# A change to a kernel

A Trainium2 kernel in raw Bass. Each change is traced through the code before it is run; then its result is given, and at the end why.

## The inputs

The reference program's inputs, by name, type and shape:

~~~text
L0_attn_x: float32 [16, 256, 128]
L0_attn_W_qkv: float32 [384, 128]
L0_attn_W_o: float32 [128, 128]
L0_ffn_ln1_g: float32 [128]
L0_ffn_ln1_b: float32 [128]
L0_ffn_ln2_g: float32 [128]
L0_ffn_ln2_b: float32 [128]
L0_ffn_wq: float32 [128, 128]
L0_ffn_bq: float32 [128]
L0_ffn_wk: float32 [128, 128]
L0_ffn_bk: float32 [128]
L0_ffn_wv: float32 [128, 128]
L0_ffn_bv: float32 [128]
L0_ffn_wo: float32 [128, 128]
L0_ffn_bo: float32 [128]
L0_ffn_gate_w: float32 [128, 8]
L0_ffn_gate_b: float32 [8]
L0_ffn_w1: float32 [8, 128, 512]
L0_ffn_b1: float32 [8, 512]
L0_ffn_w2: float32 [8, 512, 128]
L0_ffn_b2: float32 [8, 128]
L1_attn_Wqkv: float32 [384, 128]
L1_attn_bqkv: float32 [384]
L1_attn_Wout: float32 [128, 128]
L1_attn_bout: float32 [128]
L1_ffn_gate_W: float32 [8, 128]
L1_ffn_w1_e: float32 [8, 128, 512]
L1_ffn_w3_e: float32 [8, 128, 512]
L1_ffn_w2_e: float32 [8, 512, 128]
L1_ffn_w1_s: float32 [8, 128, 64]
L1_ffn_w3_s: float32 [8, 128, 64]
L1_ffn_w2_s: float32 [8, 64, 128]
~~~

## The kernel

This version passes the check below. Parts that the changes do not touch are left out, as marked.

~~~python
from contextlib import ExitStack
import concourse.bass as bass
from concourse import mybir
F32 = mybir.dt.float32
BF16 = mybir.dt.bfloat16
I32 = mybir.dt.int32
U16 = mybir.dt.uint16
ALU = mybir.AluOpType
ACT = mybir.ActivationFunctionType
AX = mybir.AxisListType.X
P = 128
SEQS, SEQ, D = 16, 256, 128
TILES = SEQS * SEQ // P
# ... lines 14 to 17 left out
EXPERTS, FF = 8, 512
CHUNKS = FF // P
GROUPS = 4
REGION = SEQS * SEQ + P
SPARE = EXPERTS * REGION
SHARED = SPARE + EXPERTS * P
SLOTS = SHARED + SEQS * SEQ
W0 = 2 * FF
W1 = 3 * FF
B0 = FF + D
# ... lines 28 to 31 left out
SHARED_BLOCKS = (0, TILES)
BLOCKS = tuple(SHARED_BLOCKS[n] + (n + 1) * TILES + EXPERTS - 1 for n in range(2))
# ... lines 34 to 42 left out
    def __init__(self, sem, per, passed=None):
        self.sem, self.per, self.passed = sem, per, passed
    def after(self, b, k=None):
        return b * self.per + (self.per if k is None else k)
# ... lines 47 to 51 left out
class Kind:
    def __init__(self, name):
# ... lines 54 to 59 left out
        self.at = [0, self.queries[0][1]]
        self.width = sum(n for _, n in self.queries)
# ... lines 62 to 67 left out
def allocate(nc, ctx, t):
    c = Chip()
    def sb(name, shape, dt):
        return ctx.enter_context(nc.sbuf_tensor(name, shape, dt))
    c.X = sb("X", [P, TILES, D], F32)
    c.A = sb("A", [P, TILES, D], F32)
# ... lines 74 to 79 left out
    c.wqkv = sb("wqkv", [P, 3, 3 * D], F32)
    c.wo = sb("wo", [P, 3, D], F32)
# ... lines 82 to 88 left out
    c.run = sb("run", [P, EXPERTS], F32)
    c.table = sb("table", [P, 2, TILES + 72], I32)
    c.padrow = sb("padrow", [P, EXPERTS], I32)
    c.zero = sb("zero", [P, D], F32)
    c.b0 = sb("b0", [P, EXPERTS * B0], BF16)
    c.three = sb("three", [P, P], BF16)
    c.ps = ctx.enter_context(nc.psum_tensor("ps", [P, 8, 512], F32))
    c.rows = nc.dram_tensor("rows", (SLOTS, D), F32).ap()
    c.outs = nc.dram_tensor("outs", (BLOCKS[1] * P, D), F32).ap()
    c.parts = nc.dram_tensor("parts", (DEEP, 2, 3, 2, HD, PAIRS * SEQ), BF16).ap()
    c.q = sb("q", [P, DEEP, PAIRS, SEQ], BF16)
    c.k = sb("k", [P, DEEP, 2, PAIRS, SEQ], BF16)
    c.v = sb("v", [P, DEEP, 2, HEADS, 32], F32)
    c.w = sb("w", [P, (EXPERTS + 1) * W1], F32)
    c.weights = ctx.enter_context(nc.semaphore("weights"))
    return c
def load_phase(nc, c, t):
    with ExitStack() as ctx:
        def sb(name, shape, dt):
# ... lines 108 to 113 stand in the diff
        part = sb("bias_part", [EXPERTS, 3, B0], BF16)
        block = ctx.enter_context(nc.Block())
        loads = [(c.X[:, :, :], t["x"].rearrange("(n p) d -> p n d", p=P)), (raw[:, :], t["b0"]),
                 (c.bc[:, :], t["bc"]), (c.col[:, :], t["col"]), (c.wqkv[:, :, :], t["wqkv"]),
                 (c.wo[:, :, :], t["wo"]), (c.gw[:, :, :], t["gw"]), (c.idf[:, :], t["idf"]),
                 (c.idb[:, :].bitcast(U16), t["idb"]),
                 (c.tri[:, :].bitcast(U16), t["tri"]), (c.mask[:, :].bitcast(U16), t["mask"])]
        @block.sync
        def _(sp):
# ... lines 123 to 129 stand in the diff
            for n in range(3):
                sp.dma_start(c.b0[n:n + 1, :].rearrange("a (e n) -> a e n", e=EXPERTS),
# ... lines 132 to 145 stand in the diff
            nc.vector.memset(c.ones[:, :], 1.0).then_inc(zeroed, 1)
            dve.wait_ge(zeroed, 1)
            nc.vector.memset(c.three[0:3, :], 1.0)
            nc.vector.memset(c.v[:, :, :, :, HD:HD + 1], 1.0)
            dve.wait_ge(loaded, 16 * len(loads))
            nc.vector.tensor_copy(c.run[:, :], c.bc[:, REGB:REGB + EXPERTS])
            steps = [(part[:, 0, :], None), (rest[:, 0, :], (raw, part[:, 0, :])), (part[:, 1, :], rest[:, 0, :]),
                     (rest[:, 1, :], (rest[:, 0, :], part[:, 1, :])), (part[:, 2, :], rest[:, 1, :])]
            for n, (dst, src) in enumerate(steps):
                if n:
                    dve.wait_ge(split, n)
                if src is None:
                    ins = nc.vector.tensor_copy(dst, raw[:, :])
                elif isinstance(src, tuple):
                    ins = nc.vector.tensor_tensor(dst, src[0][:, :], src[1], ALU.subtract)
                else:
                    ins = nc.vector.tensor_copy(dst, src)
                ins.then_inc(split, 1)
def run_pipeline(eng, body, last, lead=4):
# ... lines 165 to 169 left out
    for i in range(SEQS, last + 1):
        body(i, i % DEEP)
def live(b):
    return not isinstance(b, int) or 0 <= b < SEQS
# ... lines 174 to 184 left out
class Phase:
    def __init__(self, nc, ctx, n):
        self.nc, self.ctx, self.n = nc, ctx, n
        self.sems = []
        ctx.callback(self.close)
        self.passed = self.semaphore("waits_passed")
# ... lines 191 to 193 left out
    def semaphore(self, name):
        self.sems.append(self.nc.alloc_semaphore(f"{name}_{self.n}"))
        return self.sems[-1]
    def sb(self, name, shape, dt=F32):
        return self.ctx.enter_context(self.nc.sbuf_tensor(f"{name}_{self.n}", shape, dt))
    def count(self, name, per):
        return Count(self.semaphore(name), per, self.passed)
    def chain(self, name, per):
        return Chain(self.semaphore(name), per, self.passed)
def spread(ap, n, at):
    return ap.unsqueeze(at).broadcast_to([*ap.shape[:at], n, *ap.shape[at:]])
class Front:
    def __init__(self, ph, c, terms, twice, attn_bias):
# ... lines 207 to 210 left out
        else:
            self.y = ph.sb("y_in", [P, DEEP, max(terms, 1), 2, D])
# ... lines 213 to 216 left out
        self.n = ph.sb("n", [P, 2, D])
# ... lines 218 to 225 left out
    def gather(self, nc, pool, b, r):
# ... lines 227 to 234 left out
        nc.gpsimd.tensor_copy(self.idx[:, r, :, :], c.posn[:, bass.ds(b * 2, 2), :]).then_inc(self.idx_copied.sem, 1)
        pool.wait_ge(self.idx_copied.sem, self.idx_copied.after(b))
        stand_apart(pool, self.idx_copied, b)
        for k in range(min(self.terms, 2)):
            for t in range(2):
                nc.gpsimd.indirect_dma_start(
                    out=self.y[:, r, k, t, :], out_offset=None, in_=self.outs,
                    in_offset=bass.IndirectOffsetOnAxis(ap=self.idx[:, r, t, k:k + 1], axis=0),
                ).then_inc(self.y_landed.sem, 16)
        if self.terms == 3:
            src = c.outs[bass.ds(b * (2 * P), 2 * P), :].rearrange("(t p) d -> p t d", t=2)
            pool.dma_start(self.y[:, r, 2, :, :], src).then_inc(self.y_landed.sem, 16)
    def combine(self, nc, dve, b, r):
# ... lines 248 to 250 left out
        x = c.X[:, bass.ds(b * 2, 2), :]
# ... lines 252 to 258 left out
        if self.terms == 3:
            for k in range(2):
                for t in range(2):
                    xt = c.X[:, bass.ds(b * 2 + t, 1), :].rearrange("p a d -> p (a d)")
                    gate = c.gates[:, bass.ds(b * 2 + t, 1), k:k + 1].rearrange("p a d -> p (a d)")
# ... lines 264 to 269 left out
        for t in range(2):
            ins = nc.vector.bn_stats(self.stats[:, t, :], c.X[:, bass.ds(b * 2 + t, 1), :].rearrange("p a d -> p (a d)"))
# ... lines 272 to 300 left out
    def normalise(self, nc, dve, b, out=None):
# ... lines 302 to 305 left out
        for t in range(2):
            x = self.c.X[:, bass.ds(b * 2 + t, 1), :].rearrange("p a d -> p (a d)")
            mean = self.mv[:, t, 0:1]
            if self.twice:
                a = self.c.A[:, bass.ds(b * 2 + t, 1), :].rearrange("p a d -> p (a d)")
# ... lines 311 to 313 left out
        for t in range(2):
            x = self.c.X[:, bass.ds(b * 2 + t, 1), :].rearrange("p a d -> p (a d)")
# ... lines 316 to 318 left out
    def add_bo(self, nc, pool, b):
# ... lines 320 to 323 left out
        a = self.c.A[:, bass.ds(b * 2, 2), :]
        nc.gpsimd.tensor_tensor(a, a, spread(self.c.bc[:, BO:BO + D], 2, 1), ALU.add).then_inc(self.a_bo.sem, 1)
class Route:
    def __init__(self, ph, c, layer):
        self.c, self.layer, self.k = c, layer, layer + 1
        E = EXPERTS
        self.rows = ph.sb("rows", [P, DEEP, 2, D])
# ... lines 331 to 337 left out
        self.both = ph.sb("both", [P, DEEP, 2, E], BF16) if layer else self.best
        self.ex, self.sum = ph.sb("ex", [P, DEEP, 2, E]), ph.sb("sum", [P, 2])
        self.others = ph.sb("others", [P, 2, E])
        self.place, self.slot = ph.sb("place", [P, 2, E]), ph.sb("slot", [P, 2, 2])
        self.placed, self.at_next = ph.sb("placed", [P, 2, 2, E]), ph.sb("at_next", [P, 2, E])
        self.over_sum, self.ex_next = ph.sb("over_sum", [P, 2]), ph.sb("ex_next", [P, 2])
        self.choice_parts, self.slot_parts = (7, 5) if layer else (3, 4)
# ... lines 345 to 350 left out
        self.choose = ph.chain("choose", 13 if layer else 6)
        self.ex_done = ph.count("ex_done", 1)
        self.counted = ph.count("counted", 1)
        self.slots = ph.chain("slots", 7 if layer else 5)
# ... lines 355 to 382 left out
    def normalise(self, nc, dve, b, r, src):
# ... lines 384 to 386 left out
        if begun(b - 2):
            dve.wait_ge(self.scattered.sem, self.scattered.after(b - 2))
            if self.layer:
                dve.wait_ge(self.shared_out.sem, self.shared_out.after(b - 2))
        for t in range(2):
            ins = nc.vector.tensor_scalar(self.rows[:, r, t, :], src(t), self.mv[:, t, 0:1], self.rs[:, 1, t:t + 1],
                                          ALU.subtract, ALU.mult)
        ins.then_inc(self.rows_ready.sem, 1)
    def transpose(self, nc, pe, b, r, bank):
        pe.wait_ge(self.rows_ready.sem, self.rows_ready.after(b))
        for t in range(2):
            ins = nc.tensor.transpose(bank[:, t * P:(t + 1) * P], self.rows[:, r, t, :], self.c.idf[:, :])
        ins.then_inc(self.hT_done.sem, 1)
    def take_hT(self, nc, act, b, bank):
# ... lines 401 to 403 left out
        if self.layer:
# ... lines 405 to 409 left out
    def logits(self, nc, pe, b, bank):
        pe.wait_ge(self.hT_taken.sem, self.hT_taken.after(b))
        for t in range(2):
            ins = nc.tensor.matmul(bank[:, t * EXPERTS:(t + 1) * EXPERTS], self.hT[:, t * P:(t + 1) * P],
                                   self.c.gw[:, self.layer, :], start=True, stop=True)
        ins.then_inc(self.logits_done.sem, 1)
    def choices(self, nc, dve, b, r, bank, part):
        if not live(b) or not 0 <= part < self.choice_parts:
            return
        c, ch, E = self.c, self.choose, EXPERTS
# ... lines 420 to 423 left out
        if part == 0:
# ... lines 425 to 427 left out
            if self.layer:
# ... lines 429 to 435 left out
        if part in (1, 4):
            src, mx = (self.l, self.mx) if part == 1 else (self.others, self.mx2)
            if part == 1 and self.layer:
# ... lines 439 to 455 left out
    def gate_exp(self, nc, act, b, r):
        if not self.layer or not live(b):
# ... lines 458 to 461 left out
        E, c, m = EXPERTS, self.c, self.both[:, r, :, :]
# ... lines 463 to 469 left out
    def take_slots(self, nc, dve, b, r, bank, part):
        if not live(b) or not 0 <= part < self.slot_parts:
            return
        c, ch, E = self.c, self.slots, EXPERTS
        chosen = (self.best[:, r, :, :], self.next[:, r, :, :])[:self.k]
        if part == 0:
            dve.wait_ge(self.counted.sem, self.counted.after(b))
            ch.begin()
            ch.step(nc.vector.tensor_tensor(self.place[:, :, :], bank[:, 0:2 * E].rearrange("p (t e) -> p t e", t=2),
                                            spread(c.run[:, :], 2, 1), ALU.add))
            dve.wait_ge(ch.sem, ch.so_far(b))
            ch.step(nc.vector.tensor_tensor(c.run[:, :], bank[:, 2 * E:3 * E], c.run[:, :], ALU.add))
# ... lines 482 to 487 left out
        if part == 2:
            if self.layer:
# ... lines 490 to 492 left out
            for k in range(self.k):
                ins = nc.vector.reduce_sum(self.slot[:, :, k], self.placed[:, k, :, :], AX)
            ch.step(ins)
        if part == 3 and self.layer:
# ... lines 497 to 499 left out
            gates = c.gates[:, bass.ds(b * 2, 2), :]
# ... lines 501 to 503 left out
        if part == self.slot_parts - 1:
            for k in range(self.k):
                nc.vector.tensor_copy(c.chosen[:, k, bass.ds(b * 2, 2), :], chosen[k])
            ch.step(nc.vector.tensor_copy(c.slots[:, bass.ds(b * 2, 2), 0:self.k], self.slot[:, :, 0:self.k]))
            ch.end()
    def scatter(self, nc, pool, b, r):
# ... lines 510 to 517 left out
        nc.gpsimd.tensor_copy(self.idx[:, :, :], c.slots[:, bass.ds(b * 2, 2), :]).then_inc(self.idx_copied.sem, 1)
        pool.wait_ge(self.idx_copied.sem, self.idx_copied.after(b))
        stand_apart(pool, self.idx_copied, b)
        for k in range(self.k):
            for t in range(2):
                nc.gpsimd.indirect_dma_start(
                    out=c.rows[:, :], out_offset=bass.IndirectOffsetOnAxis(ap=self.idx[:, t, k:k + 1], axis=0),
                    in_=self.rows[:, r, t, :], in_offset=None).then_inc(self.scattered.sem, 16)
    def scatter_shared(self, nc, sp, b, r):
# ... lines 527 to 531 left out
        dst = self.c.rows[bass.ds(b * (2 * P) + SHARED, 2 * P), :].rearrange("(t p) d -> p t d", t=2)
        sp.dma_start(dst, self.rows[:, r, :, :]).then_inc(self.shared_out.sem, 16)
def attention_phase(nc, c, t, n, kind, terms, layer):
    with ExitStack() as ctx:
        ph = Phase(nc, ctx, n)
        which = {"full": 0, "causal": 1, "band": 2}[kind.name]
        biased = not kind.causal
        f = Front(ph, c, terms, kind.full, biased)
        rt = Route(ph, c, layer) if layer is not None else None
        nT = ph.sb("nT", [P, 2 * P])
        qk = ph.sb("qk", [P, 2, SEQ])
        rest = ph.sb("rest", [P, 1, 2, SEQ])
        part = ph.sb("part", [P, 3, 2, SEQ], BF16)
# ... lines 545 to 549 left out
        oT = ph.sb("oT", [P, GROUPS, SEQ])
        den, rden = ph.sb("den", [P, 4, GROUPS]), ph.sb("rden", [P, 4, GROUPS])
        o = ph.sb("o", [P, 2, D])
        onT = ph.sb("onT", [P, 2 * P])
        a1 = ph.sb("a1", [P, 2, D])
        second_ps = [c.ps[:, 2 * s:2 * s + 2, :] for s in range(2)]
        first_ps = [c.ps[:, 4 + s, :] for s in range(2)]
        pv_ps, misc = c.ps[:, 6, :], c.ps[:, 7, :]
        misc16 = misc.bitcast(BF16)
        nT_done, nT_taken = ph.count("nT_done", 1), ph.count("nT_taken", 1)
        qk_done, qk_taken = ph.count("qk_done", 1), ph.count("qk_taken", 1)
# ... lines 561 to 575 left out
        block = ctx.enter_context(nc.Block())
        def keys(qt):
            return kind.keys[qt]
        @block.sync
        def _(sp):
            load = 0
            for r in range(DEEP):
                for dst, src in ((c.q[POS_ROW:MAX_ROW, r, :, :], t["qpos"][int(kind.causal)]),
                                 (c.k[POS_ROW:SCORE_K, r, :, :, :], t["kpos"][int(kind.causal)])):
                    sp.dma_start(dst.bitcast(U16), src).then_inc(consts.sem, 16)
                    load += 1
            sp.wait_ge(consts.sem, 16 * load)
            def body(i, r):
                b, rb = i - 3, (r - 3) % DEEP
                if live(b):
                    sp.wait_ge(mT_taken.sem, mT_taken.after(b))
                    sp.dma_start(c.q[MAX_ROW:MAX_ROW + 2, rb, :, :], mT[:, :]).then_inc(max_in.sem, 16)
                b, rb = i - 1, (r - 1) % DEEP
                if live(b):
                    sp.wait_ge(split.sem, split.after(b))
                    if begun(b - DEEP):
                        sp.wait_ge(operands_in.sem, operands_in.after(b - DEEP))
                    for w in range(2):
                        dst = c.parts[rb, w].rearrange("s r d (u q) -> (r d u) s q", u=PAIRS)
                        sp.dma_start(dst, part[:, :, w, :]).then_inc(parts_out.sem, 16)
                    sp.wait_ge(parts_out.sem, parts_out.after(b))
                    if begun(b - DEEP):
                        sp.wait_ge(second_done.sem, second_done.after(b - DEEP))
                    for par in range(2):
                        row = PART_ROWS * par
                        for count in (3, 2, 1):
                            src = c.parts[rb, 0, 0:count, par]
                            sp.dma_start(c.q[row:row + HD * count, rb, :, :].rearrange("p u q -> p (u q)"),
                                         src).then_inc(operands_in.sem, 16)
                            src = c.parts[rb, 1, 3 - count:4 - count, par].broadcast_to([count, HD, PAIRS * SEQ])
                            sp.dma_start(c.k[row:row + HD * count, rb, par, :, :].rearrange("p u q -> p (u q)"),
                                         src).then_inc(operands_in.sem, 16)
                            row += HD * count
                if rt and rt.layer:
                    rt.scatter_shared(nc, sp, i - 5, (r - 5) % DEEP)
            run_pipeline(sp, body, SEQS + 5, LEAD)
            sp.wait_ge(operands_in.sem, operands_in.after(SEQS - 1))
            sp.wait_ge(max_in.sem, max_in.after(SEQS - 1))
            if rt and rt.layer:
                sp.wait_ge(rt.shared_out.sem, rt.shared_out.after(SEQS - 1))
        @block.gpsimd
        def _(pool):
            def body(i, r):
                f.gather(nc, pool, i, r)
                if live(i - 1):
                    pool.wait_ge(qk_taken.sem, qk_taken.after(i - 1))
                    stand_apart(pool, qk_taken, i - 1)
                    split.begin()
                    split.step(nc.gpsimd.tensor_tensor(rest[:, 0, :, :], qk[:, :, :], part[:, 0, :, :], ALU.subtract))
                    split.step(nc.gpsimd.tensor_tensor(part[:, 1, :, :], qk[:, :, :], part[:, 0, :, :], ALU.subtract))
                    pool.wait_ge(split.sem, split.so_far(i - 1))
                    stand_apart(pool, split, i - 1)
                    split.step(nc.gpsimd.tensor_tensor(part[:, 2, :, :], rest[:, 0, :, :], part[:, 1, :, :],
                                                       ALU.subtract))
                    split.end()
                f.rsqrt(nc, pool, i)
                if rt:
                    rt.scatter(nc, pool, i - 6, r)
                f.add_bo(nc, pool, i)
                if rt:
                    rt.rsqrt(nc, pool, i - 4)
            run_pipeline(pool, body, SEQS + 5, LEAD)
            if rt:
                pool.wait_ge(rt.scattered.sem, rt.scattered.after(SEQS - 1))
        @block.scalar
        def _(act):
            def body(i, r):
                for u in range(8):
# ... lines 649 to 670 left out
                    if u == 0 and live(i - 1):
                        act.wait_ge(qk_done.sem, qk_done.after(i - 1))
# ... lines 673 to 675 left out
                        if biased:
                            first = BQ0 if kind.full else BQ1
                            for w in range(2):
                                ins = nc.scalar.activation(qk[:, w, :], misc[:, w * SEQ:(w + 1) * SEQ], ACT.Identity,
                                                           bias=c.col[:, first + w:first + w + 1])
                        else:
                            ins = nc.scalar.activation(qk[:, :, :], misc[:, :].rearrange("p (w q) -> p w q", w=2),
# ... lines 683 to 689 left out
                    if u == 1 and rt:
                        rt.take_hT(nc, act, i - 5, misc)
                    if u == 5 and rt:
                        rt.gate_exp(nc, act, i - 5, (r - 5) % DEEP)
                    if u == 6 and live(i - 4):
                        if begun(i - 4):
                            act.wait_ge(onT_done.sem, onT_done.after(i - 4))
                        nc.scalar.activation(onT[:, :], misc[:, 0:2 * P], ACT.Copy).then_inc(onT_taken.sem, 1)
                    if u == 7 and live(i):
                        act.wait_ge(nT_done.sem, nT_done.after(i))
                        if kind.full:
                            ins = nc.scalar.activation(nT[:, :], misc[:, 0:2 * P], ACT.Identity,
                                                       bias=c.col[:, B1:B1 + 1], scale=c.col[:, G1:G1 + 1])
                        else:
                            ins = nc.scalar.activation(nT[:, :], misc[:, 0:2 * P], ACT.Copy)
                        ins.then_inc(nT_taken.sem, 1)
            run_pipeline(act, body, SEQS + 5, LEAD)
        @block.vector
        def _(dve):
            def tile(b, k):
                if kind.full:
                    return a1[:, k, :]
                return c.X[:, bass.ds(b * 2 + k, 1), :].rearrange("p a d -> p (a d)")
            def divide_tile(b, rb, qt):
                dve.wait_ge(o_turned.sem, o_turned.after(b, qt + 1))
                turned = misc[:, :].rearrange("p (j g e) -> p j g e", j=4, g=GROUPS)
# ... lines 716 to 734 left out
            def body(i, r):
                for s in range(16):
# ... lines 737 to 751 left out
                    if rt:
                        rt.choices(nc, dve, i - 5, (r - 5) % DEEP, misc, s - 6)
                        if s == 15:
                            rt.take_slots(nc, dve, i - 5, (r - 5) % DEEP, misc, 0)
                        elif s < 4:
                            rt.take_slots(nc, dve, i - 6, r, misc, s + 1)
                    if s == 9 and live(i - 1):
# ... lines 759 to 762 left out
                        bias = c.bc[:, bv:bv + D].rearrange("p (h e) -> p h e", h=HEADS)
                        for k in range(2):
                            ins = nc.vector.tensor_tensor(
                                c.v[:, (r - 1) % DEEP, k, :, 0:HD],
                                misc[:, k * D:(k + 1) * D].rearrange("p (h e) -> p h e", h=HEADS), bias, ALU.add)
# ... lines 768 to 774 left out
                    if s == 14 and live(i - 4):
                        b = i - 4
                        dve.wait_ge(out_done.sem, out_done.after(b))
                        y = misc[:, 0:2 * D].rearrange("p (k d) -> p k d", k=2)
                        x = c.X[:, bass.ds(b * 2, 2), :]
                        add_steps.begin()
                        if kind.full:
                            dve.wait_ge(f.a_bo.sem, f.a_bo.after(b))
                            add_steps.step(nc.vector.tensor_tensor(a1[:, :, :], y, c.A[:, bass.ds(b * 2, 2), :], ALU.add))
                            dve.wait_ge(add_steps.sem, add_steps.so_far(b))
                            add_steps.step(nc.vector.scalar_tensor_tensor(x, a1[:, :, :], 0.5, x, ALU.mult, ALU.add))
                        else:
                            add_steps.step(nc.vector.tensor_tensor(x, y, x, ALU.add))
                            if kind.band:
                                dve.wait_ge(add_steps.sem, add_steps.so_far(b))
                                add_steps.step(nc.vector.tensor_tensor(x, x, spread(c.bc[:, BOUT:BOUT + D], 2, 1),
# ... lines 791 to 810 left out
        @block.tensor
        def _(pe):
            def score(out, lhsT, rhs, mask):
                nc_ins = nc.tensor.matmul(out, lhsT, rhs, start=True, stop=mask is None)
                if mask is not None:
                    at, cols_ = mask
                    nc_ins = nc.tensor.matmul(out[:, at[0]:at[1]], c.idb[:, :], cols_, start=False, stop=True)
# ... lines 818 to 835 left out
            def second(b, rb, u):
# ... lines 837 to 840 left out
                for h in range(2):
                    for kt in range(2):
# ... lines 843 to 848 left out
                        at = kind.at[kt]
                        ins = score(second_ps[u % 2][:, h, at:at + count],
# ... lines 851 to 853 left out
            def values(b, rb, j):
# ... lines 855 to 861 left out
                for kt, lo, count, opens in kind.sums:
                    for g in range(GROUPS):
                        at = kind.at[kt] + lo - kind.queries[kt][0]
                        to = (j % 2) * SEQ + lo
                        ins = nc.tensor.matmul(pv_ps[32 * g:32 * g + 32, to:to + count],
                                               c.v[:, rb, kt, 4 * j + g, :],
                                               prob[:, (2 * j + g // 2) % 4, g % 2, at:at + count],
                                               start=opens, stop=not opens or kt == 1)
                ins.then_inc(pv_done.sem, 1)
# ... lines 871 to 876 stand in the diff
                        rt.counts(nc, pe, i - 5, (r - 5) % DEEP, misc)
                    if s == 2 and live(i - 3):
                        pe.wait_ge(max_steps.sem, max_steps.after(i - 3))
                        if live(i - 1):
                            pe.wait_ge(qk_cut.sem, qk_cut.after(i - 1))
                        elif rt and live(i - 6):
                            pe.wait_ge(rt.slots.sem, rt.slots.after(i - 6, 2))
# ... lines 884 to 889 left out
                    if s % 2 == 0:
                        b, unit = (i - 4, u + 5) if u < 3 else (i - 3, u - 3)
                        if live(b):
                            second(b, (r - 4 if u < 3 else r - 3) % DEEP, unit)
                    if live(i - 2):
                        first(i - 2, (r - 2) % DEEP, s)
                    if s in (3, 7, 11, 15):
# ... lines 897 to 908 stand in the diff
                        elif live(i - 6):
                            pe.wait_ge(rt.slots.sem, rt.slots.after(i - 6, 2))
                        else:
                            pe.wait_ge(add_steps.sem, add_steps.after(i - 5, 1))
                        rt.transpose(nc, pe, i - 5, (r - 5) % DEEP, misc)
                    if s == 5 and rt and live(i - 5):
                        rt.logits(nc, pe, i - 5, misc)
                    if s == 8 and live(i - 1):
# ... lines 917 to 922 left out
                        for k in range(2):
                            ins = nc.tensor.matmul(misc[:, k * D:(k + 1) * D], nT[:, k * P:(k + 1) * P],
                                                   c.wqkv[:, which, 2 * D:3 * D], start=True, stop=True)
                        ins.then_inc(v_done.sem, 1)
                    if s in (9, 11) and live(i - 4):
# ... lines 928 to 940 left out
                        for j in range(4):
                            ins = nc.tensor.transpose(misc[:, j * P:(j + 1) * P], oT[:, j, qt * P:(qt + 1) * P],
                                                      c.idf[:, :])
                        ins.then_inc(o_turned.sem, 1)
                    if s == 12 and live(i - 4):
                        pe.wait_ge(divide.sem, divide.after(i - 4))
                        for k in range(2):
                            ins = nc.tensor.transpose(misc[:, k * P:(k + 1) * P], o[:, k, :], c.idf[:, :])
                        ins.then_inc(onT_done.sem, 1)
                    if s == 13 and live(i - 4):
                        pe.wait_ge(onT_taken.sem, onT_taken.after(i - 4))
                        for k in range(2):
                            ins = nc.tensor.matmul(misc[:, k * D:(k + 1) * D], onT[:, k * P:(k + 1) * P],
                                                   c.wo[:, which, :], start=True, stop=True)
                        ins.then_inc(out_done.sem, 1)
                    if s == 15 and live(i):
# ... lines 957 to 963 left out
                        for k in range(2):
                            ins = nc.tensor.transpose(misc[:, k * P:(k + 1) * P], f.n[:, k, :], c.idf[:, :])
                        ins.then_inc(nT_done.sem, 1)
            run_pipeline(pe, body, SEQS + 5, LEAD)
def route_phase(nc, c, t, n):
    with ExitStack() as ctx:
        ph = Phase(nc, ctx, n)
# ... lines 971 to 973 left out
        block = ctx.enter_context(nc.Block())
        @block.sync
        def _(sp):
            sp.dma_start(c.w[:, :], t["w1"]).then_inc(c.weights, 16)
            def body(i, r):
                rt.scatter_shared(nc, sp, i - 2, (r - 2) % DEEP)
            run_pipeline(sp, body, SEQS + 1, LEAD)
            sp.wait_ge(rt.shared_out.sem, rt.shared_out.after(SEQS - 1))
        @block.gpsimd
        def _(pool):
            def body(i, r):
                f.rsqrt(nc, pool, i - 1)
                f.gather(nc, pool, i, r)
                rt.scatter(nc, pool, i - 3, (r - 3) % DEEP)
            run_pipeline(pool, body, SEQS + 2, LEAD)
            pool.wait_ge(rt.scattered.sem, rt.scattered.after(SEQS - 1))
        @block.vector
        def _(dve):
            def body(i, r):
                for part in range(rt.choice_parts):
                    rt.choices(nc, dve, i - 2, (r - 2) % DEEP, logit_ps, part)
                    rt.take_slots(nc, dve, i - 3, r, count_ps, part)
                b, rb = i - 1, (r - 1) % DEEP
                if live(b):
                    dve.wait_ge(f.rs_steps.sem, f.rs_steps.after(b))
                    if begun(b - DEEP):
                        dve.wait_ge(rt.scattered.sem, rt.scattered.after(b - DEEP))
                        dve.wait_ge(rt.shared_out.sem, rt.shared_out.after(b - DEEP))
                    for k in range(2):
                        x = c.X[:, bass.ds(b * 2 + k, 1), :].rearrange("p a d -> p (a d)")
                        ins = nc.vector.tensor_scalar(rt.rows[:, rb, k, :], x, f.mv[:, k, 0:1], f.rs[:, 1, k:k + 1],
                                                      ALU.subtract, ALU.mult)
                    ins.then_inc(rt.rows_ready.sem, 1)
                f.combine(nc, dve, i, r)
            run_pipeline(dve, body, SEQS + 2, LEAD)
        @block.scalar
        def _(act):
            def body(i, r):
                rt.take_hT(nc, act, i - 2, hT_ps)
                rt.gate_exp(nc, act, i - 2, (r - 2) % DEEP)
            run_pipeline(act, body, SEQS + 2, LEAD)
        @block.tensor
        def _(pe):
            def body(i, r):
                if live(i - 3):
                    rt.counts(nc, pe, i - 3, r, count_ps)
                if live(i - 2):
                    rt.transpose(nc, pe, i - 2, (r - 2) % DEEP, hT_ps)
                    rt.logits(nc, pe, i - 2, logit_ps)
            run_pipeline(pe, body, SEQS + 2, LEAD)
def moe_phase(nc, c, t, n, layer):
    E = EXPERTS
    shared, blocks = SHARED_BLOCKS[layer], BLOCKS[layer]
    stride = W1 if layer else W0
    ups = layer + 1
    with ExitStack() as ctx:
        ph = Phase(nc, ctx, n)
# ... lines 1031 to 1034 left out
        nr = blocks - shared
        ge, gen = ph.sb("ge", [P, nr, E]), ph.sb("gen", [P, nr, E])
        which, start = ph.sb("which", [P, nr]), ph.sb("start", [P, nr])
        row = ph.sb("row", [P, nr])
        x_in = ph.sb("x_in", [P, 4, D])
        xT = ph.sb("xT", [P, 2, P])
        sg = ph.sb("sg", [P, 2, FF])
        hid = ph.sb("hid", [P, 2, FF])
        hidT = ph.sb("hidT", [P, 2, FF])
        y = ph.sb("y", [P, 4, D])
        xT_ps = c.ps[:, 0, :]
        up_ps = [[c.ps[:, 1 + 2 * s + k, :] for k in range(2)] for s in range(2)]
        hT_ps = [c.ps[:, 5 + s, :] for s in range(2)]
        y_ps = c.ps[:, 7, :]
# ... lines 1049 to 1054 stand in the diff
        x_turned, x_taken = ph.count("x_turned", 1), ph.count("x_taken", 1)
        up_done, act_done, hid_done = ph.count("up_done", 1), ph.count("act_done", 1), ph.count("hid_done", 1)
        h_turned, h_taken = ph.count("h_turned", 1), ph.count("h_taken", 1)
        down_done, y_taken = ph.count("down_done", 1), ph.count("y_taken", 1)
        y_out = [ph.count(f"y_out{s}", 16) for s in range(4)]
        block = ctx.enter_context(nc.Block())
        def alive(b):
            return not isinstance(b, int) or 0 <= b < blocks
        lead = 6
        turns = (blocks - 2 - lead) // 4
        def pipeline(eng, body, before_loop=None):
# ... lines 1066 to 1072 left out
            for k in range(lead + 4 * turns, blocks + 1):
# ... lines 1074 to 1076 left out
        def table_entry(eng, which, b, top):
            return eng.value_load(c.table[0:1, which, bass.ds(b, 1)], min_val=0, max_val=top)
        @block.vector
        def _(dve):
            table.begin()
            def step(ins):
                table.step(ins)
# ... lines 1084 to 1095 stand in the diff
            step(nc.vector.reduce_sum(nblk[:, :], over[:, :, :], AX))
            step(nc.vector.tensor_tensor(tri[:, :, :], spread(nblk[:, :], E, 1),
                                         bc(TRI8, E * E).rearrange("p (a e) -> p a e", a=E), ALU.mult))
            step(nc.vector.reduce_sum(ends[:, :], tri[:, :, :], AX))
            step(nc.vector.tensor_tensor(ge[:, :, :], spread(bc(BLOCKNO, nr), E, 2), spread(ends[:, :], nr, 1),
                                         ALU.is_ge))
            step(nc.vector.tensor_tensor(gen[:, :, :], ge[:, :, :], spread(nblk[:, :], nr, 1), ALU.mult))
            nc.vector.reduce_sum(which[:, :], ge[:, :, :], AX)
            step(nc.vector.reduce_sum(start[:, :], gen[:, :, :], AX))
            step(nc.vector.tensor_tensor(start[:, :], bc(BLOCKNO, nr), start[:, :], ALU.subtract))
            nc.vector.tensor_scalar(c.table[:, 1, shared:shared + nr], which[:, :], float(E - 1), None, ALU.min)
            step(nc.vector.tensor_scalar(row[:, :], which[:, :], float(REGION), None, ALU.mult))
# ... lines 1108 to 1112 left out
            for k in range(layer + 1):
# ... lines 1114 to 1117 left out
            nc.vector.tensor_copy(c.run[:, :], bc(REGB, E))
            table.end()
            def body(turn, k):
# ... lines 1121 to 1124 left out
                if alive(i - 1):
# ... lines 1126 to 1129 left out
                    nc.vector.tensor_copy(y[:, (k - 1) % 4, :], y_ps[:, 0:D]).then_inc(y_taken.sem, 1)
                if layer and alive(i + 1):
# ... lines 1132 to 1135 left out
        @block.scalar
        def _(act):
            def body(turn, k):
                i = turn * 4 + k
                if alive(i + 1):
                    act.wait_ge(up_done.sem, up_done.after(i + 1))
                    if layer:
                        ins = nc.scalar.activation(sg[:, (k + 1) % 2, :], up_ps[(k + 1) % 2][0], ACT.Silu)
                    else:
                        if begun(i - 1):
                            act.wait_ge(h_turned.sem, h_turned.after(i - 1))
                        ins = nc.scalar.activation(hid[:, (k + 1) % 2, :], up_ps[(k + 1) % 2][0], ACT.Relu)
                    ins.then_inc(act_done.sem, 1)
                if alive(i + 2):
                    act.wait_ge(x_turned.sem, x_turned.after(i + 2))
                    if layer:
                        ins = nc.scalar.activation(xT[:, k % 2, :], xT_ps[:, 0:P], ACT.Copy)
                    else:
                        ins = nc.scalar.activation(xT[:, k % 2, :], xT_ps[:, 0:P], ACT.Identity,
                                                   bias=c.col[:, B2:B2 + 1], scale=c.col[:, G2:G2 + 1])
                    ins.then_inc(x_taken.sem, 1)
            pipeline(act, body)
# ... lines 1158 to 1175 stand in the diff
            def body(turn, k):
                i = turn * 4 + k
                if alive(i + 5):
                    sp.wait_ge(x_turned.sem, x_turned.after(i + 1))
                    load(turn, k + 5)
                if alive(i - 1):
                    if begun(i - 1):
                        sp.wait_ge(y_taken.sem, y_taken.after(i - 1))
                    sp.dma_start(c.outs[bass.ds((i - 1) * P, P), :], y[:, (k - 1) % 4, :]).then_inc(y_out[(k - 1) % 4].sem, 16)
            pipeline(sp, body, pad if layer else None)
            for b in range(blocks - 4, blocks):
                sp.wait_ge(*moved(y_out, 0, b))
        @block.tensor
        def _(pe):
            hidden = hid_done if layer else act_done
            pe.wait_ge(c.weights, 16 * (layer + 1))
            if layer:
                pe.wait_ge(shared_ready.sem, shared_ready.after(0))
# ... lines 1194 to 1196 left out
            def look_up(turn, first, count):
                _, values = nc.values_load_multi_w_load_instructions(
                    c.table[0:1, 1, bass.ds(turn * 4 + first, count)], engines=[mybir.EngineType.PE],
                    min_val=0, max_val=E - 1 + layer, skip_runtime_bounds_check_because="the table holds experts only")
                for k in range(count):
                    expert[first + k] = values[k]
            def body(turn, k):
# ... lines 1204 to 1208 left out
                if alive(i + 1):
# ... lines 1210 to 1213 left out
                    for w in range(ups):
                        ins = nc.tensor.matmul(up_ps[(k + 1) % 2][w], xT[:, (k + 1) % 2, :],
                                               c.w[:, bass.ds(e * stride + w * FF, FF)], start=True, stop=bool(layer))
                        if not layer:
                            ins = nc.tensor.matmul(up_ps[(k + 1) % 2][w], c.three[:, :],
                                                   c.b0[:, bass.ds(e * B0, FF)], start=False, stop=True)
# ... lines 1220 to 1232 left out
                if alive(i - 1):
# ... lines 1234 to 1238 left out
                    for f in range(CHUNKS):
                        ins = nc.tensor.matmul(y_ps[:, 0:D], hidT[:, (k - 1) % 2, f * P:(f + 1) * P],
                                               c.w[:, bass.ds(e * stride + (ups * FF + f * D), D)], start=f == 0,
                                               stop=bool(layer) and f == CHUNKS - 1)
                    if not layer:
                        ins = nc.tensor.matmul(y_ps[:, 0:D], c.three[:, :], c.b0[:, bass.ds(e * B0 + FF, D)],
# ... lines 1245 to 1249 left out
def final_phase(nc, c, t, n):
    deep = 5
    with ExitStack() as ctx:
        ph = Phase(nc, ctx, n)
# ... lines 1254 to 1258 left out
        block = ctx.enter_context(nc.Block())
        @block.gpsimd
        def _(pool):
            for b in range(SEQS):
                r = b % deep
                if b >= deep:
                    pool.wait_ge(added.sem, added.after(b - deep))
                for k in range(2):
                    for tile in range(2):
                        row = c.posn[:, 2 * b + tile, k:k + 1]
                        nc.gpsimd.indirect_dma_start(
                            out=y[:, r, k, tile, :], out_offset=None, in_=c.outs[0:BLOCKS[1] * P, :],
                            in_offset=bass.IndirectOffsetOnAxis(ap=row, axis=0)).then_inc(landed[r].sem, 16)
        @block.scalar
        def _(act):
            for b in range(SEQS):
                r = b % deep
                if b >= deep:
                    act.wait_ge(added.sem, added.after(b - deep))
                src = c.outs[b * 2 * P:(b + 1) * 2 * P, :].rearrange("(t p) d -> p t d", t=2)
                act.dma_start(y[:, r, 2, :, :], src).then_inc(shared_landed[r].sem, 16)
        @block.vector
        def _(dve):
            for b in range(SEQS):
                r = b % deep
                dve.wait_ge(landed[r].sem, landed[r].after(b // deep))
                added.begin()
                for k in range(2):
                    for tile in range(2):
                        x = c.X[:, 2 * b + tile, :]
                        ins = nc.vector.scalar_tensor_tensor(x, y[:, r, k, tile, :], c.gates[:, 2 * b + tile, k:k + 1],
                                                             x, ALU.mult, ALU.add)
                    added.step(ins)
                    dve.wait_ge(added.sem, added.so_far(b))
                x = c.X[:, 2 * b:2 * b + 2, :]
                dve.wait_ge(shared_landed[r].sem, shared_landed[r].after(b // deep))
                added.step(nc.vector.scalar_tensor_tensor(x, y[:, r, 2, :, :], 0.25 / EXPERTS, x, ALU.mult, ALU.add))
                added.end()
        @block.sync
        def _(sp):
            for b in range(SEQS):
                sp.wait_ge(added.sem, added.after(b))
                sp.dma_start(t["out"].rearrange("(n p) d -> p n d", p=P)[:, 2 * b:2 * b + 2, :],
                             c.X[:, 2 * b:2 * b + 2, :]).then_inc(stored.sem, 16)
            sp.wait_ge(stored.sem, stored.after(SEQS - 1))
def macaron(nc, t, stop=99):
    with ExitStack() as ctx:
        c = allocate(nc, ctx, t)
# ... lines 1307 to 1319 left out
def lay_out(inputs):
# ... lines 1321 to 1325 left out
    def over_partitions(*rows):
        return np.ascontiguousarray(np.broadcast_to(np.concatenate(rows)[None, :], (P, sum(len(r) for r in rows))))
    turn = np.arange(D).reshape(PAIRS, 2, HD).transpose(1, 2, 0).reshape(D)
# ... lines 1329 to 1331 left out
    wqkv = np.stack([qkv(i["L0_ffn_wq"], i["L0_ffn_wk"], i["L0_ffn_wv"]),
                     qkv(l0[:, 0:D], l0[:, D:2 * D], l0[:, 2 * D:]),
                     qkv(l1[:, 0:D], l1[:, D:2 * D], l1[:, 2 * D:])], axis=1)
    wo = np.stack([i["L0_ffn_wo"], i["L0_attn_W_o"].T, i["L1_attn_Wout"].T], axis=1)
    gw = np.stack([i["L0_ffn_gate_w"], i["L1_ffn_gate_W"].T], axis=1)
    def down(w):
        return w.reshape(-1, CHUNKS, P, D).transpose(2, 0, 1, 3).reshape(P, -1, FF)
# ... lines 1339 to 1341 left out
    w1 = np.concatenate([*up, np.concatenate([down(i["L1_ffn_w2_e"]), down(i["L1_ffn_w2_s"].reshape(1, FF, D))],
# ... lines 1343 to 1350 left out
    pads[:, 1] = np.maximum(0, q + P + 31 - (SEQ - 1))
    floor[pads > 0] = 0.0
    bc = np.concatenate([over_partitions(
        i["L0_ffn_bo"], i["L0_ffn_bv"], np.zeros(D, f32), b1[2 * D:], i["L1_attn_bout"],
        i["L0_ffn_gate_b"], np.arange(8, 0, -1).astype(f32), tri8.ravel(), (np.arange(8) * REGION).astype(f32)),
        floor, pads, over_partitions((np.arange(TILES) * P).astype(f32), np.arange(72).astype(f32))], axis=1)
    col = np.stack([i["L0_ffn_ln1_g"], i["L0_ffn_ln1_b"], i["L0_ffn_bq"][turn], i["L0_ffn_bk"][turn],
                    i["L0_ffn_ln2_g"], i["L0_ffn_ln2_b"], b1[0:D][turn], b1[D:2 * D][turn]], axis=1)
# ... lines 1359 to 1365 left out
    def thirds(x):
        x, parts = x.astype(f32), []
        for _ in range(3):
# ... lines 1369 to 1373 left out
    pos = np.arange(SEQ)
    qpos = np.zeros((2, 12, PAIRS, SEQ), f32)
    kpos = np.zeros((2, 14, 2, PAIRS, SEQ), f32)
    kpos[:, 12, 0], kpos[:, 13, 1] = 1.0, 1.0
    for par in range(2):
        s = slopes[par::2]
        r = 6 * par
        qpos[1, r:r + 3] = thirds(np.ascontiguousarray(np.broadcast_to(s[:, None], (PAIRS, SEQ))))
# ... lines 1382 to 1384 left out
    out = {
        "x": i["L0_attn_x"].reshape(-1, D), "bc": bc, "col": col, "wqkv": wqkv, "wo": wo, "gw": gw, "w0": w0, "w1": w1,
# ... lines 1387 to 1390 left out
def kernel(**inputs):
# ... lines 1392 to 1397 left out
    t["out"] = nc.dram_tensor("out_x", (SEQS * SEQ, D), F32, kind="ExternalOutput").ap()
    macaron(nc, t)
    r = _run(nc, [{f"in_{k}": v for k, v in arrays.items()}], core_ids=[0])
    return r.results[0]["out_x"].reshape(SEQS, SEQ, D)
~~~

## The check

Each version is built for the chip and then run in the instruction-level simulator with its race detector on. The run must end, and the outputs must be finite and agree with the reference within bounds. A version can fail by a data race, a semaphore race, a deadlock, NaN or inf, wrong values, a read of memory that it has not written, or a refusal by the build. The simulator fills memory that was never written with NaN and refuses most reads of bytes that still belong to an earlier tile.

## Change 1, to the kernel above

~~~diff
--- before.py
+++ after.py
@@ -108,6 +108,7 @@
             return ctx.enter_context(nc.sbuf_tensor(name, shape, dt))
         loaded = ctx.enter_context(nc.semaphore("loaded"))
         zeroed = ctx.enter_context(nc.semaphore("zeroed"))
+        zero_block = ctx.enter_context(nc.semaphore("zero_block"))
         split = ctx.enter_context(nc.semaphore("split"))
         raw = sb("bias_raw", [EXPERTS, B0], F32)
         rest = sb("bias_rest", [EXPERTS, 2, B0], F32)
@@ -123,7 +124,7 @@
             for dst, src in loads:
                 sp.dma_start(dst, src).then_inc(loaded, 16)
             sp.wait_ge(loaded, 16 * len(loads))
-            sp.wait_ge(zeroed, 1)
+            sp.wait_ge(zero_block, 1)
             for e in range(EXPERTS):
                 sp.dma_start(c.rows[SPARE + e * P:SPARE + (e + 1) * P, :], c.zero[:, :]).then_inc(loaded, 16)
             sp.wait_ge(split, 5)
@@ -132,14 +133,16 @@
                              part[:, n, :]).then_inc(loaded, 16)
             sp.wait_ge(loaded, 16 * (len(loads) + EXPERTS + 3))
             sp.dma_start(c.w[:, 0:EXPERTS * W0], t["w0"]).then_inc(c.weights, 16)
+        @block.gpsimd
+        def _(pool):
+            nc.gpsimd.memset(c.k[:, :, :, :, :], 0.0)
         @block.vector
         def _(dve):
-            nc.vector.memset(c.zero[:, :], 0.0)
+            nc.vector.memset(c.zero[:, :], 0.0).then_inc(zero_block, 1)
             nc.vector.memset(c.q[:, :, :, :], 0.0)
-            nc.vector.memset(c.k[:, :, :, :, :], 0.0)
-            nc.vector.memset(c.v[:, :, :, :, :], 0.0)
             nc.vector.memset(c.b0[:, :], 0.0)
             nc.vector.memset(c.three[:, :], 0.0)
+            nc.vector.memset(c.v[:, :, :, :, :], 0.0)
             nc.vector.memset(c.mhalf[:, :], -0.5)
             nc.vector.memset(c.posn[:, :, :], 0)
             nc.vector.memset(c.slots[:, :, :], 0.0)
@@ -871,6 +874,12 @@
             def body(i, r):
                 for s in range(16):
                     u = s // 2
+                    if s == 0 and live(i - 1):
+                        pe.wait_ge(nT_taken.sem, nT_taken.after(i - 1))
+                        for w in range(2):
+                            ins = nc.tensor.matmul(misc[:, w * SEQ:(w + 1) * SEQ], c.wqkv[:, which, w * D:(w + 1) * D],
+                                                   nT[:, :], start=True, stop=True)
+                        ins.then_inc(qk_done.sem, 1)
                     if s == 15 and rt and live(i - 5):
                         if live(i - 4):
                             pe.wait_ge(add_steps.sem, add_steps.after(i - 4, 1))
@@ -897,12 +906,6 @@
                         b, j = (i - 4, 2 + s // 4) if s < 8 else (i - 3, s // 4 - 2)
                         if live(b):
                             values(b, (r - 4 if s < 8 else r - 3) % DEEP, j)
-                    if s == 0 and live(i - 1):
-                        pe.wait_ge(nT_taken.sem, nT_taken.after(i - 1))
-                        for w in range(2):
-                            ins = nc.tensor.matmul(misc[:, w * SEQ:(w + 1) * SEQ], c.wqkv[:, which, w * D:(w + 1) * D],
-                                                   nT[:, :], start=True, stop=True)
-                        ins.then_inc(qk_done.sem, 1)
                     if s == 3 and rt and live(i - 5):
                         if live(i - 3):
                             pe.wait_ge(mT_taken.sem, mT_taken.after(i - 3))
@@ -1049,6 +1052,7 @@
         shifts, pick = ph.sb("shifts", [P, E]), ph.sb("pick", [P, TILES, E])
         shift = ph.sb("shift", [P, TILES])
         table = ph.chain("table", 13 + 2 * (layer + 1))
+        padrow_ready = ph.count("padrow_ready", 1)
         table_ready, shared_ready = ph.count("table_ready", 1), ph.count("shared_ready", 1)
         padded = ph.count("padded", 16 * E)
         x_landed = [ph.count(f"x_landed{s}", 16) for s in range(4)]
@@ -1084,12 +1088,12 @@
                 dve.wait_ge(table.sem, table.so_far(0))
             def bc(at, k):
                 return c.bc[:, at:at + k]
+            nc.vector.tensor_copy(c.padrow[:, :], c.run[:, :]).then_inc(padrow_ready.sem, 1)
             if layer:
                 nc.vector.tensor_scalar(c.table[:, 0, 0:shared], bc(BLOCKNO, shared), float(P), float(SHARED),
                                         ALU.mult, ALU.add)
                 nc.vector.tensor_scalar(c.table[:, 1, 0:shared], bc(BLOCKNO, shared), 0.0, float(E), ALU.mult,
                                         ALU.add).then_inc(shared_ready.sem, 1)
-            nc.vector.tensor_copy(c.padrow[:, :], c.run[:, :])
             step(nc.vector.tensor_tensor(cnt[:, :], c.run[:, :], bc(REGB, E), ALU.subtract))
             step(nc.vector.tensor_tensor(over[:, :, :], spread(cnt[:, :], TILES, 2), spread(bc(MULT128, TILES), E, 1),
                                          ALU.is_gt))
@@ -1158,18 +1162,23 @@
         @block.sync
         def _(sp):
             def pad():
+                sp.wait_ge(padrow_ready.sem, padrow_ready.after(0))
+                _, rows = nc.values_load_multi_w_load_instructions(
+                    c.padrow[0:1, 0:E], engines=[mybir.EngineType.SP], min_val=0, max_val=SPARE - P,
+                    skip_runtime_bounds_check_because="a region's last free slot lies before the spare blocks")
+                for e in range(E):
+                    sp.dma_start(c.rows[bass.ds(rows[e], P), :], c.zero[:, :]).then_inc(padded.sem, 16)
+                sp.wait_ge(padded.sem, padded.after(0))
                 sp.wait_ge(table_ready.sem, table_ready.after(0))
-                for e in range(E):
-                    at = sp.value_load(c.padrow[0:1, e:e + 1], min_val=0, max_val=SPARE - P)
-                    sp.dma_start(c.rows[bass.ds(at, P), :], c.zero[:, :]).then_inc(padded.sem, 16)
-                sp.wait_ge(padded.sem, padded.after(0))
             def load(turn, k):
                 if layer and isinstance(turn * 4 + k, int) and k < shared:
                     at = SHARED + k * P
                 else:
                     at = table_entry(sp, 0, turn * 4 + k, SLOTS - P)
                 sp.dma_start(x_in[:, k % 4, :], c.rows[bass.ds(at, P), :]).then_inc(x_landed[k % 4].sem, 16)
-            if not layer:
+            if layer:
+                sp.wait_ge(shared_ready.sem, shared_ready.after(0))
+            else:
                 pad()
             for k in range(3):
                 load(0, k)
~~~

### Trace

1. The hunks, in order.
 - load_phase allocates a semaphore `zero_block`.
 - The sync queue waits `zero_block` 1 in place of `zeroed` 1, before the eight DMAs from `c.zero` to the spare rows of `c.rows`.
 - The memset of `c.k` moves from Vector to a new gpsimd block. The `c.zero` memset increments `zero_block`. The `c.v` memset moves behind `c.b0` and `c.three`.
 - In the tensor body of attention_phase, the q/k matmuls into `misc` (bank 7) at s == 0 move to the top of the trip.
 - moe_phase gains a count `padrow_ready`. The copy of `c.run` into `c.padrow` moves ahead of the `if layer` writes and increments it.
 - `pad()` waits `padrow_ready`, loads eight values at once, issues the eight padding DMAs, waits `padded`, then waits `table_ready`. For layer 1, sync waits `shared_ready` before its first loads.

2. Does the narrower wait on `zero_block` leave a sync DMA uncovered? The spare-row DMAs read only `c.zero`, and `nc.vector.memset(c.zero[:, :], 0.0).then_inc(zero_block, 1)` signals on that very instruction. The later DMAs into rows 0 to 2 of `c.b0` overwrite bytes that Vector zeroed. They stand behind `sp.wait_ge(split, 5)`. The first split increment is issued after `dve.wait_ge(zeroed, 1)`, and `zeroed` is incremented by the `c.ones` memset, which follows the `c.b0` memset on Vector's FIFO. The chain holds. `c.w` is not memset here.

3. `zeroed` now has one incrementer and one waiter, both on Vector. `zero_block` has one increment, 0 to 1, and one wait. Neither can be met by a different increment.

4. The `c.v` move: after the zero fill comes the ones memset, then `dve.wait_ge(zeroed, 1)`, then `memset(c.v[..., HD:HD + 1], 1.0)`. The fill still precedes the wait, so the ones column is written last. `c.three[0:3]` keeps the same cover.

5. The `c.k` memset on GpSimd: the operand is SBUF bf16, the whole tensor, starting at partition 0. The Trainium skill's GPSIMD page lists memset among that engine's operations, and only PSUM is closed to it. Nothing else in load_phase touches `c.k`; the load list names X, raw, bc, col, wqkv, wo, gw, idf, idb, tri and mask. The next writers are the attention phase's position DMAs into `c.k[POS_ROW:SCORE_K, ...]`, issued on sync at once. Can they run while the memset is in flight? The memset carries no increment. Formerly Vector's later waits on `zeroed` and `split` proved it complete before Vector left the block. Now only the exit of `nc.Block()` stands between. The context closes at the end of load_phase, and SBUF tensors such as `bias_raw` are released there and reused by the next phase, so the exit has to join all engines, Pool included. Whether that join waits for a Pool instruction's completion or only its dispatch is in the builder, not in the printed lines. No printed line shows it failing to join, so this is the main residual doubt.

6. q/k matmuls, bank 7. Take i = 1: PE's prior trip i = 0 ended at s == 15 with the `f.n` transposes into `misc[:, 0:256]` and `nT_done`. ACT at u == 7 copies it and increments `nT_taken` to 1. At i = 1, s = 0 PE waits `nT_taken.after(0)` = 1, then writes columns 0 to 511. In the old order only `second(i - 4, .., 5)`, `first(i - 2, .., 0)` and the unprinted lines 884 to 889 stood before it.

7. Could an older reader of bank 7 have been excluded only by waits inside those calls? Take i = 8. At trip 7, s = 15, PE writes counts for block 2 to columns 0 to 23 after `add_steps.after(3, 1)`, which covers Vector's read of the projection at s = 14. DVE reads the counts in part 0 of take_slots. The transposes of block 7 then overwrite columns 0 to 255, so the counts must already be read by then; lines 957 to 963, which stand before them, are unprinted. Since `nT_taken.after(7)` follows those transposes, it inherits every such wait. Take_slots parts 1 to 4 at s < 4 take the bank as an argument, and only part 0 prints a read of it. The move adds no printed overlap.

8. Is there a cycle? ACT's nT copy for block i - 1 needs ACT to have passed trip i - 1. Units of `second` that PE issued by s = 14 of that trip go to unit 4 of block i - 4, and values at s = 15 are issued too. If ACT's u == 7 needed unit 5 of that block, PE would now wait first and never issue it. ACT's exp lines 649 to 670 are unprinted. ACT's `qk_done` work at u == 0 does pair with PE's s == 0, and eight ACT slots pair with eight even PE steps, so u == 7 pairs with s == 14. For i = 16, the last live q/k, trip 15 ran nT for 15, so the wait has its increment. At i = 17 `live(16)` is false and nothing is issued.

9. The neighbours after the move: `first` and `second` write banks 0 to 5, so the swapped matmuls share no bank with them. v matmuls at s == 8 read `nT` before the next transposes at s == 15, as before, so ACT's overwrite of nT is untouched.

10. Padding: `tensor_copy(c.padrow, c.run)` reads `c.run`, final from the earlier phase; the reset of `c.run` comes later in the same Vector queue, after many step waits. The copy is not a `step`, so the chain total 13 + 2·(layer + 1) is unchanged. `padrow_ready` rises to 1 once.

11. The loaded values: `c.padrow[0:1, 0:E]` is one partition, eight int32. The bound is SPARE - P = 8·4224 - 128 = 33664. The largest value is 7·4224 + 4096 = 33664, which fits. The helper is already used in this form on PE for a run of a row; eight live registers on SP is a modest load. Writes are 128 rows inside each region. `padded` reaches 16·8 = 128, as declared.

12. Layer 0: `pad()` ends with `table_ready`, so `load(0, k)` reads a finished `c.table`. Layer 1: the first loads use static `SHARED + k * P` and the lead trips reach block 10, below 32. `pad` goes in as before_loop, still ending with `table_ready`, before table entries are read. The added `shared_ready` wait is met by a Vector instruction that waits on nothing from sync.

13. Forecast: no step found an unordered access or an unmet wait. The riskiest new access is the Pool memset of `c.k` against the next phase's DMAs, closed by the exit of `nc.Block()`; second is the early nT wait on PE, closed by the pairing of ACT's u == 7 with s == 14. A pass is expected.

Verdict before the run: it passes the check (chance of passing: 85 in 100).

### Result

The version failed with a semaphore race.

~~~text
SemaphoreRace: SP (I-151) increments semaphore 133:operands_in_0 from 192 to 208 and is not ordered after PE (I-2974)'s wait for it >= 192, which can be met by SP (I-135) (incremented it to 16), SP (I-136) (incremented it to 32), SP (I-137) (incremented it to 48), SP (I-138) (incremented it to 64), SP (I-139) (incremented it to 80), SP (I-140) (incremented it to 96), SP (I-141) (incremented it to 112), SP (I-142) (incremented it to 128), SP (I-143) (incremented it to 144), SP (I-144) (incremented it to 160), SP (I-145) (incremented it to 176), SP (I-146) (incremented it to 192) and also by SP (I-136) (incremented it to 32), SP (I-137) (incremented it to 48), SP (I-138) (incremented it to 64), SP (I-139) (incremented it to 80), SP (I-140) (incremented it to 96), SP (I-141) (incremented it to 112), SP (I-142) (incremented it to 128), SP (I-143) (incremented it to 144), SP (I-144) (incremen
~~~

## Trying a fix

SP raises `operands_in` by 2 x 3 x 2 x 16 = 192 a block: I-135 to I-146 make block 0's count, I-151 is block 1's first increment. I-2974 is PE's wait for block 0, likely in the left-out `first`; the message is cut after its second list. Formerly, at i = 2, `first(0, ...)` preceded the q/k matmuls of block 1, so `qk_done`, `qk_taken`, `split` and `parts_out` led from that wait to I-151. The moved matmuls start this chain before the wait. A repair must order block 0's increments before block 1's. An SP wait for the previous block would do, but a PE wait ahead of the moved matmuls also restores the order before `part` is overwritten. No other printed DMA count loses its order.

~~~diff
--- before.py
+++ after.py
@@ -876,4 +876,6 @@
                     u = s // 2
                     if s == 0 and live(i - 1):
+                        if live(i - 2):
+                            pe.wait_ge(operands_in.sem, operands_in.after(i - 2))
                         pe.wait_ge(nT_taken.sem, nT_taken.after(i - 1))
                         for w in range(2):
~~~

Block 1's increments now follow the early PE wait for 192, and therefore block 0's twelve increments; the later wait counts only those too. The early wait asks for operands sent in SP's previous trip and should need nothing that PE issues after it. No count or space total changes. The remaining risks are a hidden cycle through the early `nT_taken` wait, or a left-out order that `second` or `first` supplied. A pass is likely. Chance of passing: 83 in 100.

The patched version passed the check.

The pass confirms that the early PE wait on `operands_in` closes the reported race, and that no cycle or second fault showed under it; the patched version was not run on a chip. The patch cures the fault and keeps the move. It gives up part of the overlap: the q/k matmuls still precede `second` and `first`, but not block i - 2's operand DMAs. Placing I-2974 in `first` was a guess, as the try said. The alternative SP wait was not tried. Two sentences of the try need correction. The message is cut inside its second list, not after it. "A repair must order block 0's increments before block 1's" is too strict: separate semaphores for neighbouring blocks could also keep block 1's increments out of block 0's count, and that was not tried either.

## Why change 1 failed

An increment that a wait did not count is safe when it is ordered after that wait or after the increments that the wait counted. After the change I-151 was ordered after neither; before it, PE's issue order alone gave the order. The Trainium skill's DMA page gives the danger: with DMAs in flight sharing a semaphore, a later one's early engine increments can fill the count. No chip run is shown here.

The trace in hindsight. Step 6 is true but stops short. It wrote that "only `second(i - 4, .., 5)`, `first(i - 2, .., 0)` and the unprinted lines 884 to 889 stood before it", and then step 7 asked about bank 7 readers alone, step 9 about banks and `nT`. Step 6 also ran i = 1, where `live(i - 2)` is false and the matmuls overtake no printed call; i = 2 is the first trip where `first` precedes the matmuls. Step 3 covered only `zeroed` and `zero_block`. Step 13 is the false step: it called the early nT wait "closed by the pairing of ACT's u == 7 with s == 14", but that pairing answers only the deadlock question of step 8.

No step followed `qk_done` onward to the DMAs that it releases. SP's own waits on `operands_in` in the trip reach back only to `b - DEEP`, so they did not hold blocks 0 and 1 apart; PE's order had to.

Step 5's doubt over the Pool memset of `c.k` concerns lines that the patched version keeps, and it passed with them.

To carry over. When a producing instruction moves ahead of other work on its engine, follow its increment through every engine to the instructions and DMAs it releases, and check whether they increment a semaphore that the overtaken work still waits on. If they do, those increments need to be ordered after that wait or after the increments it counts. Do this on the first trip where both are live.
